# A change to a kernel

A Trainium2 kernel in Tile for eight cores. Each change is traced through the code before it is run; then its result is given, and at the end why.

## The inputs

From the reference program:

~~~python
kernel_name = 'mk_adj_preln_d1_adj_256_ff77d3'
def setup_float32(seed: int = 0):
    np.random.seed(seed)
    _w = jnp.asarray
    def _rec_inputs():
        import jax
        import jax.numpy as jnp
        _gk = jax.random.key(0)
        x = 7.22e-05 + 1 * jax.random.normal(jax.random.fold_in(_gk, 1), (64, 256, 256), jnp.float32)
        _a = jax.random.bernoulli(jax.random.fold_in(_gk, 2), 0.0625, (64, 256, 256))
        _a = jnp.logical_or(_a, jnp.swapaxes(_a, -1, -2))
        _a = jnp.logical_or(_a, jnp.eye(256, dtype=bool))
        _af = _a.astype(jnp.float32)
        adj = _af
        return x, adj
    x, adj = _rec_inputs()
    def _L0_gnn_setup():
        import jax, jax.numpy as jnp
        import numpy as np
        from jax import lax
        DIM = 256
        EPS = 1e-05
        def _bn(h, g, b, m, v):
            scale = g / jnp.sqrt(v + EPS)
            return h * scale[None, :, None] + (b - m * scale)[None, :, None]
        def _conv1d(h, w, pad):
            return lax.conv_general_dilated(h, w, window_strides=(1,), padding=[(pad, pad)], dimension_numbers=('NCH', 'OIH', 'NCH'))
        key = jax.random.key(0)
        ks = jax.random.split(key, 16)
        bs, n, d = (16, 2048, DIM)
        s = 0.05
        return {'x': jax.random.normal(ks[0], (bs, n, d), jnp.float32), 'mask': jnp.ones((bs, n, n), jnp.float32), 'w_se': jax.random.normal(ks[1], (3, d), jnp.float32) * s, 'b_se': jnp.zeros((3,), jnp.float32), 'conv1_w': jax.random.normal(ks[2], (d, d, 1), jnp.float32) * s, 'bn1_g': jnp.ones((d,), jnp.float32), 'bn1_b': jnp.zeros((d,), jnp.float32), 'bn1_m': jnp.zeros((d,), jnp.float32), 'bn1_v': jnp.ones((d,), jnp.float32), 'conv2_w': jax.random.normal(ks[3], (d, d, 17), jnp.float32) * s, 'bn2_g': jnp.ones((d,), jnp.float32), 'bn2_b': jnp.zeros((d,), jnp.float32), 'bn2_m': jnp.zeros((d,), jnp.float32), 'bn2_v': jnp.ones((d,), jnp.float32), 'w_msg': jax.random.normal(ks[4], (d, d), jnp.float32) * s, 'b_msg': jnp.zeros((d,), jnp.float32), 'w_ih': jax.random.normal(ks[5], (3 * d, 2 * d), jnp.float32) * s, 'b_ih': jnp.zeros((3 * d,), jnp.float32), 'w_hh': jax.random.normal(ks[6], (3 * d, d), jnp.float32) * s, 'b_hh': jnp.zeros((3 * d,), jnp.float32)}
    _L0_gnn_all = _L0_gnn_setup()
    _L0_gnn_in = {k: v for k, v in _L0_gnn_all.items() if k in ('w_se', 'b_se', 'conv1_w', 'bn1_g', 'bn1_b', 'bn1_m', 'bn1_v', 'conv2_w', 'bn2_g', 'bn2_b', 'bn2_m', 'bn2_v', 'w_msg', 'b_msg', 'w_ih', 'b_ih', 'w_hh', 'b_hh', )}
    del _L0_gnn_all
    return {
        "x": x,
        "adj": adj,
        "L0_gnn_w_se": _L0_gnn_in["w_se"],
        "L0_gnn_b_se": _L0_gnn_in["b_se"],
        "L0_gnn_conv1_w": _L0_gnn_in["conv1_w"],
        "L0_gnn_bn1_g": _L0_gnn_in["bn1_g"],
        "L0_gnn_bn1_b": _L0_gnn_in["bn1_b"],
        "L0_gnn_bn1_m": _L0_gnn_in["bn1_m"],
        "L0_gnn_bn1_v": _L0_gnn_in["bn1_v"],
        "L0_gnn_conv2_w": _L0_gnn_in["conv2_w"],
        "L0_gnn_bn2_g": _L0_gnn_in["bn2_g"],
        "L0_gnn_bn2_b": _L0_gnn_in["bn2_b"],
        "L0_gnn_bn2_m": _L0_gnn_in["bn2_m"],
        "L0_gnn_bn2_v": _L0_gnn_in["bn2_v"],
        "L0_gnn_w_msg": _L0_gnn_in["w_msg"],
        "L0_gnn_b_msg": _L0_gnn_in["b_msg"],
        "L0_gnn_w_ih": _L0_gnn_in["w_ih"],
        "L0_gnn_b_ih": _L0_gnn_in["b_ih"],
        "L0_gnn_w_hh": _L0_gnn_in["w_hh"],
        "L0_gnn_b_hh": _L0_gnn_in["b_hh"],
    }
def setup_inputs():
    return {k: jnp.asarray(v).astype(jnp.bfloat16) for k, v in setup_float32(0).items()}
~~~

## The kernel

This version passes the check below.

~~~python
import concourse.bass as bass
import concourse.tile as tile
from concourse import mybir
from concourse.masks import make_identity
from concourse.replica_groups import get_cc_xor_peer_info
BF = mybir.dt.bfloat16
F32 = mybir.dt.float32
ALU = mybir.AluOpType
ACTF = mybir.ActivationFunctionType
ALL = ("core_a", "core_b", "hbm")
EPS = 1e-5
def input_shard_spec():
    return {
        "x": (ALL, None, None),
        "adj": (ALL, None, None),
        "L0_gnn_conv2_w": (ALL, None, None),
    }
def kernel(tc, ins, outs):
    nc = tc.nc
    x, adj = ins["x"], ins["adj"]
    g = {k[len("L0_gnn_"):]: v for k, v in ins.items() if k.startswith("L0_gnn_")}
    out = outs[0]
    NP = 4
    from contextlib import ExitStack
    st = ExitStack()
    const = st.enter_context(tc.sbuf_pool(name="const", bufs=1))
    work = st.enter_context(tc.sbuf_pool(name="work", bufs=2))
    cst = ExitStack()
    psp = st.enter_context(tc.psum_pool(name="psp", bufs=8))
    conv = cst.enter_context(tc.sbuf_pool(name="conv", bufs=1))
    def ps(shape, dt=F32, name="ps"):
        return psp.tile(shape, dt, name=name, tag="ps")
    ev1 = const.tile([128, 256, 18], BF, name="ev1")
    ev2 = [conv.tile([128, 256, 24], BF, name="ev2%d" % i) for i in range(3)]
    pid = nc.sync.partition_id()
    ident = const.tile([128, 128], BF, name="ident")
    make_identity(nc, ident[:])
    xs = [const.tile([128, 4, 256], BF, name="xs%d" % j) for j in range(NP)]
    mk = [const.tile([128, 4, 256], BF, name="mk%d" % j) for j in range(NP)]
    def load_pair(eng, dst, src, j):
        eng.dma_start(out=dst[:].rearrange("k (b a) d -> k b (a d)", b=2), in_=src[2 * j:2 * j + 2].rearrange("b (k a) d -> k b (a d)", a=2))
    c2n = const.tile([96, 258, 17], BF, name="c2n", tag="c2n_xc")
    vb = const.tile([128, 2, 14], BF, name="vb")
    wse = const.tile([128, 2, 4], BF, name="wse")
    epsb = const.tile([128, 1], F32, name="epsb")
    junk = const.tile([128, 1], F32, name="junk")
    signs = const.tile([128, 2, 4], F32, name="signs")
    warm = const.tile([128, 512], BF, name="warm")
    wn1 = const.tile([128, 2, 256], BF, name="wn1")
    wnm = const.tile([128, 2, 256], BF, name="wnm")
    gn = const.tile([32, 3, 768], BF, name="gn")
    one0 = const.tile([128, 128], BF, name="one0")
    bmsg = const.tile([128, 256], BF, name="bmsg")
    bse = const.tile([128, 3], BF, name="bse")
    half = const.tile([128, 4], F32, name="half")
    c1 = conv.tile([128, 2, 2, 3, 8, 70], BF, name="c1")
    dT = conv.tile([128, 2, 2, 3, 8, 70], BF, name="dT")
    dS = conv.tile([128, 2, 2, 3, 8, 70], BF, name="dS")
    dD = conv.tile([128, 2, 2, 3, 8, 70], BF, name="dD")
    FG = const.tile([128, 8, 128], BF, name="FG")
    GT = const.tile([128, 8, 128], BF, name="GT")
    FT = const.tile([128, 8, 128], BF, name="FT")
    v = nc.vector
    v.memset(warm[:], 0.0)
    v.memset(one0[:], 0.0)
    v.memset(epsb[:], EPS)
    for i, c in enumerate((1.0, -1.0, 0.5, -0.5)):
        v.memset(signs[:, :, i:i + 1], c)
    v.memset(half[:], -0.5)
    def load_vec(eng, c, n):
        w = g[n][:].shape[0] // 256
        if w == 1:
            eng.dma_start(out=vb[:, :, c], in_=g[n][:].rearrange("(k p) -> p k", p=128))
        else:
            for q in range(w):
                eng.dma_start(out=vb[:, :, c + q], in_=g[n][256 * q:256 * q + 256].rearrange("(k p) -> p k", p=128))
    def load_filters(eng, j):
        to = c2n[32 * j:32 * j + 32].rearrange("p i t -> p (i t)")[:, 17 - 2 * j:17 - 2 * j + 256 * 17]
        eng.dma_start(out=to, in_=g["conv2_w"][:, :, :].rearrange("o i t -> o (i t)"))
    for b in range(2):
        nc.sync.dma_start(out=xs[0][:, 2 * b:2 * b + 2, :].rearrange("k a d -> k (a d)"), in_=x[b].rearrange("(k a) d -> k (a d)", a=2))
    load_filters(nc.sync, 0)
    load_pair(nc.sync, xs[1], x, 1)
    nc.sync.dma_start(out=wn1[:], in_=g["conv1_w"][:, :, 0].rearrange("(t p) i -> p t i", p=128))
    nc.sync.dma_start(out=wnm[:], in_=g["w_msg"][:, :].rearrange("(t p) i -> p t i", p=128))
    load_vec(nc.sync, 2, "bn1_m")
    load_vec(nc.sync, 1, "bn1_b")
    nc.sync.dma_start(out=bse[:], in_=g["b_se"][:].partition_broadcast(128))
    load_filters(nc.sync, 1)
    load_filters(nc.sync, 2)
    for i, n in enumerate(["bn2_g", "bn2_b", "bn2_m", "bn2_v"]):
        load_vec(nc.sync, 4 + i, n)
    load_pair(nc.sync, xs[2], x, 2)
    for lo, hi, n in ((0, 512, "w_ih"), (512, 768, "w_hh")):
        nc.sync.dma_start(out=gn[:, :, lo:hi], in_=g[n][:, :].rearrange("(g o) k -> o g k", g=3)[bass.ds(pid * 32, 32), :, :])
    load_pair(nc.sync, xs[3], x, 3)
    nc.sync.dma_start(out=bmsg[:], in_=g["b_msg"][:].partition_broadcast(128))
    load_vec(nc.sync, 8, "b_ih")
    load_vec(nc.sync, 11, "b_hh")
    load_pair(nc.sync, mk[0], adj, 0)
    load_pair(nc.sync, mk[1], adj, 1)
    load_pair(nc.sync, mk[2], adj, 2)
    load_pair(nc.sync, mk[3], adj, 3)
    cc = cst.enter_context(tc.collective(
        replica_groups=[list(range(8))],
        shared_outs=[ev1[:]] + [e[:] for e in ev2], sems=4))
    ET = mybir.EngineType
    order = ExitStack()
    order.enter_context(tc.manual_schedule(engines={ET.PE, ET.Activation, ET.DVE, ET.Pool}))
    pm1 = const.tile([32, 4, 32], BF, name="pm1")
    idb = ident[:32, :32].unsqueeze(1)
    nc.gpsimd.tensor_copy(pm1[:, 0:3, :], idb.to_broadcast([32, 3, 32]))
    nc.gpsimd.tensor_scalar(pm1[:, 3:4, :], idb, -1.0, None, ALU.mult)
    load_vec(nc.gpsimd, 3, "bn1_v")
    load_vec(nc.gpsimd, 0, "bn1_g")
    for c in range(3):
        nc.gpsimd.dma_start(out=wse[:, :, c], in_=g["w_se"][c, :].rearrange("(k p) -> p k", p=128))
    def keep_warm(n):
        pwarm = ps([128, 512], F32, "pwarm")
        for _ in range(n):
            nc.tensor.matmul(pwarm[:], lhsT=one0[:], rhs=warm[:], start=True, stop=True)
    for k in range(2):
        cm = c1[:, k].rearrange("p e x b q -> p (e x b) q")
        v.memset(cm[:, :, 0:2], 0.0)
        v.memset(cm[:, :, 66:70], 0.0)
    v.memset(one0[0:1, :], 1.0)
    pick = const.tile([96, 2, 4, 32], BF, name="pick")
    pk = nc.gpsimd
    pk.memset(pick[:], 0.0)
    for j in range(3):
        one = ident[32 * j:32 * j + 32, 32 * j:32 * j + 32].unsqueeze(1)
        to = pick[32 * j:32 * j + 32]
        lo, hi = ((0, 3), (1, 2), (1, 4))[j]
        pk.tensor_copy(to[:, 0, lo:hi, :], one.to_broadcast([32, hi - lo, 32]))
        if j == 1:
            pk.tensor_scalar(to[:, 0, 2:3, :], one, -1.0, None, ALU.mult)
    pk.tensor_scalar(pick[:, 1], pick[:, 0], -1.0, None, ALU.mult)
    def run(fs):
        for f in fs:
            f()
    LN = {}
    def ln_tiles(j):
        LN[j] = [work.tile(sh, F32, name=n) for sh, n in (([128, 4, 6], "stt"), ([128, 4, 2], "mv"), ([128, 4], "rs"), ([128, 4], "nb"))]
        LN[j].append(work.tile([128, 4, 256], BF, name="hp"))
    def ln_sums(j, ts=range(4)):
        for t in ts:
            v.bn_stats(LN[j][0][:, t, :], xs[j][:, t, :])
    def ln_moments(j):
        stt, mv, rs, nb, hp = LN[j]
        for t in range(4):
            v.bn_aggr(mv[:, t, :], stt[:, t, :])
    def ln_scale(j, act):
        stt, mv, rs, nb, hp = LN[j]
        if act:
            nc.scalar.activation(rs[:], mv[:, :, 1], ACTF.Sqrt, bias=epsb[:])
        else:
            v.tensor_scalar(rs[:], mv[:, :, 1], EPS, None, ALU.add)
            nc.gpsimd.tensor_tensor(rs[:], rs[:], half[:, 0:4], ALU.pow)
    def ln_shift(j):
        stt, mv, rs, nb, hp = LN[j]
        v.reciprocal(rs[:], rs[:])
        v.scalar_tensor_tensor(nb[:], mv[:, :, 0], -1.0, rs[:], ALU.mult, ALU.mult)
    def ln_rows(j, on):
        stt, mv, rs, nb, hp = LN[j]
        for t, e in on:
            if e is nc.scalar:
                e.activation(hp[:, t, :], xs[j][:, t, :], ACTF.Identity, scale=rs[:, t:t + 1], bias=nb[:, t:t + 1])
            else:
                e.tensor_scalar(hp[:, t, :], xs[j][:, t, :], mv[:, t, 0:1], rs[:, t:t + 1], ALU.subtract, ALU.mult)
    def ln_stats(j):
        ln_tiles(j)
        ln_sums(j)
        ln_moments(j)
        ln_scale(j, False)
    def ln_apply(j):
        ln_rows(j, [(t, v) for t in range(4)])
    hT = const.tile([128, 2, 2048], BF, name="hT")
    xn = const.tile([128, 2, 2048], BF, name="xn")
    xc = const.tile([128, 2, 8, 2, 128], BF, name="xc", tag="c2n_xc")
    def h_transpose(j, on=(0, 0)):
        evac = []
        for k in range(2):
            ph = ps([128, 4, 128], BF, "ph")
            for t in range(4):
                nc.tensor.transpose(ph[:, t, :], LN[j][4][:, t, k * 128:(k + 1) * 128], ident[:])
            dst, src = hT[:, k, 512 * j:512 * j + 512], ph[:].rearrange("p t q -> p (t q)")
            if on[k] == 0:
                evac.append(lambda dst=dst, src=src: nc.scalar.activation(dst, src, ACTF.Relu))
            else:
                evac.append(lambda dst=dst, src=src: v.tensor_scalar(dst, src, 0.0, None, ALU.max))
        return evac
    m2 = [conv.tile([128, 32, 2, 4, 3], BF, name="m2%d" % i) for i in range(3)]
    inc2 = []
    pcs = {}
    PLACE = ((slice(0, 3), slice(0, 3)), (slice(1, 3), slice(2, 4)), (slice(1, 4), slice(0, 3)))
    def conv_weights(X, ks=(0, 1)):
        for k in ks:
            pc = ps([128, 4, 3, 32], F32, "pc")
            terms = []
            for b in range(3):
                if X:
                    terms.append((b, slice(0, 4), 96, 6 * b, pick[:, 1]))
                t = 6 * b + (0, 1, -1)[X]
                if X and t >= 0:
                    rows = 64 if t + 4 > 16 else 96
                    terms.append((b, slice(0, 4), rows, t, pick[0:rows, 0]))
                else:
                    terms += [(b, to, 32, t + 2 * i, pm1[:, c, :]) for i, (to, c) in enumerate(PLACE) if t + 2 * i >= 0]
            for n, (b, to, rows, t, rhs) in enumerate(terms):
                nc.tensor.matmul(pc[:, to, b, :], lhsT=c2n[0:rows, 128 * k + 1:128 * k + 129, t], rhs=rhs,
                                 start=n == 0, stop=n == len(terms) - 1, skip_group_check=True)
            pcs[X, k] = pc
    def conv_weights_copy(X, ks=(0, 1), copy=nc.scalar.copy):
        for k in ks:
            copy(m2[X][:, :, k].rearrange("p o i b -> p (i b) o"), pcs[X, k][:].rearrange("p i b o -> p (i b) o"))
    def conv_weights_send(X):
        inc2.append(cc.remote_dma_broadcast_einops(ev2[X][:].rearrange("p (r o) f -> p r (o f)", r=8), m2[X][:].rearrange("p o k i b -> p (o k i b)"), remote_sem=cc.sems[1 + X], repeat="R p f -> S p R f"))
    vec = const.tile([128, 2, 14], F32, name="vec")
    s12 = const.tile([128, 2, 2], F32, name="s12")
    b12 = const.tile([128, 2, 2], F32, name="b12")
    b1, s1, b2, s2 = b12[:, :, 0:1], s12[:, :, 0:1], b12[:, :, 1:2], s12[:, :, 1:2]
    sv = const.tile([128, 2, 4], F32, name="sv")
    brz = const.tile([128, 2, 3], F32, name="brz")
    def vectors_scale(n):
        s, b, w = s12[:, :, n], b12[:, :, n], vb[:, :, 4 * n:4 * n + 4]
        return [lambda: v.reciprocal(s, s),
                lambda: v.tensor_tensor(s, s, w[:, :, 0], ALU.mult),
                lambda: v.tensor_tensor(b, s, w[:, :, 2], ALU.mult),
                lambda: v.tensor_tensor(b, w[:, :, 1], b, ALU.subtract)]
    def vectors_root(n):
        nc.scalar.activation(s12[:, :, n], vb[:, :, 4 * n + 3], ACTF.Sqrt, bias=epsb[:])
    def vectors_rest():
        v.tensor_tensor(sv[:], s2.to_broadcast([128, 2, 4]), signs[:], ALU.mult)
    w1t = const.tile([128, 2, 256], BF, name="w1t")
    wmt = const.tile([128, 2, 256], BF, name="wmt")
    def local_weights(wn, wt, copy):
        pw = ps([128, 2, 256], BF, "pw")
        for k in range(2):
            for o in range(2):
                nc.tensor.transpose(pw[:, k, o * 128:(o + 1) * 128], wn[:, o, k * 128:(k + 1) * 128], ident[:])
        return lambda: copy(wt[:], pw[:])
    m1 = const.tile([128, 32, 6, 3], BF, name="m1")
    inc1 = []
    def gate_weights():
        pg = ps([128, 6, 96], BF, "pg")
        for k in range(6):
            for q in range(3):
                nc.tensor.transpose(pg[:, k, 32 * q:32 * q + 32], gn[:, q, k * 128:(k + 1) * 128], ident[:32, :32])
        pcs["g"] = pg
    def gate_weights_send():
        pg = pcs["g"]
        nc.scalar.copy(m1[:].rearrange("p o k g -> p (k g) o"), pg[:].rearrange("p k (g o) -> p (k g) o", g=3))
        inc1.append(cc.remote_dma_broadcast_einops(ev1[:].rearrange("p (r o) f -> p r (o f)", r=8), m1[:].rearrange("p o k g -> p (o k g)"), remote_sem=cc.sems[0], repeat="R p f -> S p R f"))
    def conv1(j):
        jb = slice(2 * j, 2 * j + 2)
        evac = []
        p1s = [ps([128, 512], F32, "p1") for o in range(2)]
        ko = [(k, o) for k in range(2) for o in range(2)]
        for k, o in sorted(ko, key=lambda a: a[::-1]) if j else ko:
            nc.tensor.matmul(p1s[o][:], lhsT=w1t[:, k, o * 128:(o + 1) * 128], rhs=hT[:, k, 512 * j:512 * j + 512], start=k == 0, stop=k == 1)
        for o, p1 in enumerate(p1s):
            for e in range(2):
                evac.append(lambda o=o, e=e, p1=p1: nc.scalar.activation(
                    c1[:, o, e, 0:2, jb, 2:66], p1[:].rearrange("p (b a q e) -> p e a b q", e=2, a=2, b=2)[:, e], ACTF.Relu, bias=b1[:, o, :], scale=s1[:, o, :]))
        return evac
    CS, SS, DS, TS = (t[:].rearrange("p o e x b q -> p o e x (b q)") for t in (c1, dS, dD, dT))
    def sequence_sums(j, xs_=slice(0, 3), first=True):
        f = slice(140 * j, 140 * j + 139)
        f1 = slice(140 * j + 1, 140 * j + 140)
        cf = CS[:, :, :, :, 140 * j:140 * j + 140]
        ops = [lambda: v.tensor_tensor(cf[:, :, :, 2], cf[:, :, :, 0], cf[:, :, :, 1], ALU.add)] if first else []
        for e, fe in ((0, f), (1, f1)):
            ops.append(lambda e=e, fe=fe: v.tensor_tensor(SS[:, :, e, xs_, f], CS[:, :, 0, xs_, fe], CS[:, :, 1, xs_, f], ALU.add))
        return ops
    def sequence_taps(j, xs_=slice(0, 3)):
        f = slice(140 * j, 140 * j + 139)
        f1 = slice(140 * j + 1, 140 * j + 140)
        for e in range(2):
            nc.gpsimd.tensor_tensor(TS[:, :, e, xs_, f], CS[:, :, e, xs_, f], CS[:, :, e, xs_, f1], ALU.subtract)
    def sequence_differences(j, e, pairs=1):
        f = slice(140 * j, 140 * (j + pairs) - 1)
        f1 = slice(140 * j + 1, 140 * (j + pairs))
        if e == 0:
            v.tensor_tensor(DS[:, :, 0, :, f], CS[:, :, 1, :, f], CS[:, :, 0, :, f], ALU.subtract)
        else:
            v.tensor_tensor(DS[:, :, 1, :, f], CS[:, :, 0, :, f1], CS[:, :, 1, :, f], ALU.subtract)
    def sequences(j):
        run(sequence_sums(j, slice(2, 3)))
        sequence_taps(j, slice(2, 3))
        for e in range(2):
            sequence_differences(j, e)
        run(sequence_sums(j, slice(0, 2), False))
        sequence_taps(j, slice(0, 2))
    MS, SE = {}, {}
    sf = const.tile([128, 8, 3], F32, name="sf")
    bias = bmsg[:].unsqueeze(1).to_broadcast([128, 2, 256])
    def messages_bias(j, b):
        nc.gpsimd.tensor_tensor(MS[j][:, b], MS[j][:, b], bias, ALU.add)
    def messages_relu(j, b):
        nc.scalar.activation(MS[j][:, b], MS[j][:, b], ACTF.Relu)
    def messages(j, bs=(0, 1)):
        if j not in MS:
            MS[j] = work.tile([128, 2, 2, 256], BF, name="msg")
            SE[j] = ps([128, 4, 4], F32, "pse")
        msg, pse = MS[j], SE[j]
        evac = []
        for b in bs:
            b0 = 512 * j + 256 * b
            pm = ps([128, 2, 256], F32, "pm")
            for tt in range(2):
                for k in range(2):
                    lw = hT[:, k, b0 + 128 * tt:b0 + 128 * tt + 128]
                    nc.tensor.matmul(pm[:, tt, :], lhsT=lw, rhs=wmt[:, k, :], start=k == 0, stop=k == 1, skip_group_check=True)
            if j < 2:
                evac.append(lambda b=b, pm=pm: nc.scalar.copy(msg[:, b], pm[:]))
            else:
                evac.append(lambda b=b, pm=pm: (v.tensor_tensor(msg[:, b], pm[:], bias, ALU.add), messages_relu(j, b)))
        for b in bs:
            for tt in range(2):
                for k in range(2):
                    lw = hT[:, k, 512 * j + 256 * b + 128 * tt:512 * j + 256 * b + 128 * tt + 128]
                    nc.tensor.matmul(pse[:, 2 * b + tt, 0:3], lhsT=lw, rhs=wse[:, k, 0:3], start=k == 0, stop=k == 1)
        return evac
    def coordinates(j):
        pse = SE[j]
        v.tensor_tensor(sf[:, 4 * (j % 2):4 * (j % 2) + 4, :], pse[:, :, 0:3], bse[:].unsqueeze(1).to_broadcast([128, 4, 3]), ALU.add)
    s2t = const.tile([128, 8, 3], F32, name="s2t")
    sq = const.tile([128, 8, 1], F32, name="sq")
    def features():
        hi, lo = FG[:, :, 32:35], FG[:, :, 35:38]
        v.tensor_tensor(s2t[:], sf[:], sf[:], ALU.mult)
        v.tensor_copy(hi, sf[:])
        v.tensor_reduce(sq[:], s2t[:], mybir.AxisListType.X, ALU.add, negate=True)
        v.tensor_tensor(lo, sf[:], hi, ALU.subtract)
        v.tensor_copy(FG[:, :, 44:45], sq[:])
        v.tensor_scalar(FG[:, :, 0:3], hi, 2.0, None, ALU.mult)
        v.tensor_scalar(FG[:, :, 3:6], hi, 2.0, None, ALU.mult)
        v.tensor_tensor(FG[:, :, 45:46], sq[:], FG[:, :, 44:45], ALU.subtract)
        v.tensor_copy(FG[:, :, 38:44], FG[:, :, 32:38])
        v.tensor_scalar(FG[:, :, 6:9], lo, 2.0, None, ALU.mult)
        v.tensor_scalar(FG[:, :, 9:12], lo, 2.0, None, ALU.mult)
        return v.tensor_copy(FG[:, :, 14:16], FG[:, :, 44:46])
    def features_transpose():
        pf = ps([128, 8, 128], BF, "pf")
        for i in range(8):
            nc.tensor.transpose(pf[:, i, :], FG[:, i, :], ident[:])
        nc.scalar.copy(FT[:], pf[:])
        v.tensor_copy(GT[0:16], FT[32:48])
    AT = {}
    def attend(j, b):
        pmk = ps([128, 2, 256], BF, "pmk")
        for a in range(2):
            mv2 = mk[j][:, 2 * b + a, :].rearrange("n (k q) -> n q k", q=2)
            for tt in range(2):
                nc.tensor.transpose(pmk[:, tt, a * 128:(a + 1) * 128], mv2[:, tt, :], ident[:])
        pd = ps([128, 2, 256], F32, "pd")
        i = 4 * (j % 2) + 2 * b
        for tt in range(2):
            nc.tensor.matmul(pd[:, tt, :], lhsT=FT[:, i + tt, :], rhs=GT[:, i:i + 2, :], start=True, stop=True)
        ex = work.tile([128, 2, 256], BF, name="ex")
        at = work.tile([128, 2, 256], BF, name="at")
        nc.scalar.activation(ex[:], pd[:], ACTF.Exp)
        v.tensor_tensor(at[:], ex[:], pmk[:], ALU.mult)
        AT[j, b] = at
    def aggregate(j, b):
        px = ps([128, 2, 256], F32, "px")
        for o in range(2):
            for tt in range(2):
                nc.tensor.matmul(px[:, o, :], lhsT=MS[j][:, b, tt, o * 128:(o + 1) * 128], rhs=AT[j, b][:, tt, :], start=tt == 0, stop=tt == 1)
        nc.scalar.copy(xn[:, :, 512 * j + 256 * b:512 * j + 256 * b + 256], px[:])
    def gate_functions():
        nc.scalar.activation(junk[:], AT[3, 1][:, 0, 0:1], ACTF.Sigmoid)
    SEQ = {0: 2, 1: 1, 2: 0}
    SHIFT = {0: ((0, -2), (1, -1), (0, 1)), 1: ((1, -2), (0, 0), (1, 1))}
    def prod(X, i, o, gp):
        pp = ps([128, 256], F32, "pp%d" % i)
        d = (dT, dS, dD, dT)[i]
        for k in range(2):
            for b in range(3):
                e, sh = SHIFT[min(i, 1)][b]
                nc.tensor.matmul(pp[:].rearrange("p (b q) -> p b q", b=4), lhsT=ev2[X][:, 128 * o:128 * o + 128, (k * 4 + i) * 3 + b],
                                 rhs=d[:, k, e, SEQ[X], 4 * gp:4 * gp + 4, sh + 2:sh + 66], start=k == 0 and b == 0, stop=k == 1 and b == 2)
        return pp
    hv = hT[:].rearrange("p o (b a q e) -> p o b a q e", a=2, e=2, q=64)
    xv = xc[:].rearrange("p o b a (q e) -> p o b a q e", e=2)
    def conv2(gp):
        gb = slice(4 * gp, 4 * gp + 4)
        def stt_(o, out_, psum, si, in1):
            latest[0] = v.scalar_tensor_tensor(out_[:], psum[:], sv[:, o, si:si + 1], in1[:], ALU.mult, ALU.add).ins
        acc = [{n: conv.tile([128, 256], F32, name="acc%s%d" % (n, o)) for n in ("s", "M0", "M1")} for o in range(2)]
        for o in range(2):
            pp = prod(0, 1, o, gp)
            nc.scalar.activation(acc[o]["s"][:], pp[:], ACTF.Copy, scale=sv[:, o, 2:3])
            yield
        for o in range(2):
            pp = prod(0, 2, o, gp)
            stt_(o, acc[o]["M0"], pp, 2, acc[o]["s"])
            stt_(o, acc[o]["M1"], pp, 3, acc[o]["s"])
            yield
        for o in range(2):
            pp = prod(0, 0, o, gp)
            stt_(o, acc[o]["M0"], pp, 0, acc[o]["M0"])
            yield
            pp = prod(0, 3, o, gp)
            stt_(o, acc[o]["M1"], pp, 1, acc[o]["M1"])
            yield
        for X in (1, 2):
            a = X - 1
            for o in range(2):
                U = conv.tile([128, 256], F32, name="U", bufs=3)
                V = conv.tile([128, 256], F32, name="V", bufs=3)
                pp = prod(X, 1, o, gp)
                stt_(o, U, pp, 2, acc[o]["M0"])
                stt_(o, V, pp, 2, acc[o]["M1"])
                yield
                pp = prod(X, 2, o, gp)
                stt_(o, U, pp, 2, U)
                stt_(o, V, pp, 3, V)
                for c, W in ((0, U), (1, V)):
                    wv = W[:].rearrange("p (b q) -> p b q", b=4)
                    nc.gpsimd.tensor_tensor(wv, wv, hv[:, o, gb, a, :, c], ALU.add)
                yield
                for i, si, c, W in ((0, 0, 0, U), (3, 1, 1, V)):
                    pp = prod(X, i, o, gp)
                    stt_(o, W, pp, si, W)
                    nc.scalar.activation(xv[:, o, gb, a, :, c], W[:].rearrange("p (b q) -> p b q", b=4), ACTF.Relu, bias=b2[:, o, :])
                    yield
    keep_warm(7)
    ln_tiles(0)
    ln_tiles(1)
    ln_sums(0)
    ln_moments(0)
    ln_scale(0, True)
    conv_weights(0, (0,))
    ln_shift(0)
    ln_rows(0, [(0, v), (3, nc.scalar), (1, v), (2, v)])
    vectors_root(0)
    local_weights(wn1, w1t, nc.scalar.copy)()
    h0 = h_transpose(0, (1, 0))
    wm_copy = local_weights(wnm, wmt, v.tensor_copy)
    conv_weights(0, (1,))
    scale1 = vectors_scale(0)
    ln_sums(1, (0,))
    scale1.pop(0)()
    run(h0)
    scale1.pop(0)()
    wm_copy()
    run(scale1)
    ln_sums(1, (1, 2, 3))
    ln_moments(1)
    conv_weights_copy(0)
    conv_weights_send(0)
    pk.memset(FG[:], 0.0)
    pk.memset(FG[:, :, 12:14], 1.0)
    pk.memset(FG[:, :, 46:48], 1.0)
    pk.memset(GT[:], 0.0)
    p10 = conv1(0)
    run(p10[:2])
    ln_scale(1, True)
    p10[2]()
    ln_shift(1)
    ln_rows(1, [(0, v), (3, nc.scalar), (1, v), (2, v)])
    p10[3]()
    vectors_root(1)
    m0 = messages(0)
    run(m0)
    conv_weights(1, (0,))
    conv_weights_copy(1, (0,), v.tensor_copy)
    keep_warm(2)
    coordinates(0)
    h1 = h_transpose(1, (1, 1))
    run(h1)
    conv_weights(1, (1,))
    conv_weights_copy(1, (1,))
    p11 = conv1(1)
    scale2 = vectors_scale(1)
    for f in sequence_sums(0):
        f()
        scale2.pop(0)()
    sequence_taps(0)
    run(p11)
    sequence_differences(0, 0)
    run(scale2)
    vectors_rest()
    m1_ = messages(1)
    conv_weights(2)
    run(sequence_sums(1, slice(2, 3)))
    sequence_differences(1, 0)
    sequence_differences(0, 1, 2)
    run(sequence_sums(1, slice(0, 2), False))
    run(m1_)
    conv_weights_send(1)
    conv_weights_copy(2)
    sequence_taps(1, slice(2, 3))
    sequence_taps(1, slice(0, 2))
    conv_weights_send(2)
    nc.scalar.activation(junk[:], epsb[:], ACTF.Exp)
    coordinates(1)
    latest = [features().ins]
    order.close()
    order.enter_context(tc.manual_schedule(engines={ET.PE, ET.Pool}))
    def arrive(X):
        cc.wait_inc(cc.sems[1 + X], inc2[X], acquire=[ev2[X][:]])
    for X in range(3):
        arrive(X)
    def later(f, *a):
        with tc.issue_after(latest[0]):
            f(*a)
    def gate_biases():
        v.tensor_copy(vec[:, :, 8:14], vb[:, :, 8:14])
        v.tensor_tensor(brz[:], vec[:, :, 8:11], vec[:, :, 11:14], ALU.add)
    pieces = [
        None,
        lambda: later(ln_stats, 2),
        lambda: (messages_bias(0, 0), messages_bias(0, 1)),
        lambda: (gate_weights(), gate_weights_send(), messages_bias(1, 0)),
        lambda: (features_transpose(), messages_bias(1, 1)),
        lambda: (messages_relu(0, 0), messages_relu(0, 1)),
        None,
        lambda: (later(ln_stats, 3), messages_relu(1, 0)),
        None,
        lambda: (attend(0, 0), messages_relu(1, 1)),
        lambda: (attend(0, 1), later(ln_apply, 2)),
        None,
        None,
        lambda: (aggregate(0, 0), run(h_transpose(2))),
        lambda: (aggregate(0, 1), attend(1, 0), later(ln_apply, 3)),
        lambda: (run(conv1(2)), later(gate_biases)),
        lambda: (attend(1, 1), sequences(2)),
        lambda: (aggregate(1, 0), run(h_transpose(3))),
        lambda: run(conv1(3)),
        lambda: aggregate(1, 1),
        None,
        lambda: sequences(3),
        lambda: run(messages(2)),
        None,
        lambda: run(messages(3)),
        lambda: coordinates(2),
        lambda: (coordinates(3), features()),
        None,
        None,
        None,
        None,
        features_transpose,
        None,
        None,
        lambda: attend(2, 0),
        lambda: attend(2, 1),
        None,
        lambda: (aggregate(2, 0), attend(3, 0)),
        lambda: (aggregate(2, 1), attend(3, 1), gate_functions()),
        None,
        lambda: aggregate(3, 0),
        lambda: aggregate(3, 1),
    ]
    for gp in range(2):
        for _ in conv2(gp):
            piece = pieces.pop(0) if pieces else None
            if piece:
                piece()
    assert not pieces
    cc.wait_inc(cc.sems[0], inc1[0], acquire=[ev1[:]])
    cst.close()
    units = [(t, 2) for t in range(0, 12, 2)] + [(t, 1) for t in range(12, 16)]
    outp = st.enter_context(tc.sbuf_pool(name="outp", bufs=2, reuse_waits="tile"))
    ob = [outp.tile([128, 7, 256 * T], BF, name="ob%d" % i, bufs=1) for i, (t0, T) in enumerate(units)]
    cc = st.enter_context(tc.collective(replica_groups=[list(range(8))], shared_outs=[o[:] for o in ob], sems=len(units)))
    xf = xc[:].rearrange("p o b a q -> p o (b a q)")
    ov = out[:, :, :].rearrange("(r q) (k a) d -> k r q (a d)", q=8, a=2)
    def rows_of(ranks, batch, t, T):
        return ov[:, ranks, batch, 256 * t:256 * (t + T)]
    def wg(kt, gate, o):
        return ev1[:, 128 * o:128 * o + 128, kt * 3 + gate]
    def to_rank0(logical):
        return get_cc_xor_peer_info(logical, logical % 8)
    def send(i, om):
        t0, T = units[i]
        for arm in tc.SwitchCoreId([ET.Pool, ET.SP], n=128):
            rank = arm.logical % 8
            if rank:
                to = to_rank0(arm.logical)
                cc.remote_dma(ob[i][:, rank - 1, :], om[:].rearrange("p t d -> p (t d)"), remote_sem=cc.sems[i],
                              pid=to.peer_pid, routing_id=to.peer_routing_id, dma_engine_mask=to.peer_dma_mask)
            else:
                total = sum(bin(to_rank0(arm.logical + r).peer_dma_mask).count("1") for r in range(1, 8))
                if i == 0:
                    cc.wait_entry_barrier(synchronizes=[o[:] for o in ob])
                cc.wait_inc(cc.sems[i], total, acquire=[ob[i][:]])
                for t in range(t0, t0 + T, 2):
                    w = min(T, 2)
                    nc.sync.dma_start(out=rows_of(slice(1, 8), t // 2, t % 2, w), in_=ob[i][:, :, 256 * (t - t0):256 * (t - t0 + w)])
    order.close()
    order.enter_context(tc.manual_schedule(engines={ET.PE, ET.Activation, ET.DVE, ET.Pool, ET.SP}))
    late = []
    pos, oms = {}, {}
    GATE_KT = {"r": (0, (4, 5, 2, 3, 0, 1)), "hn": (2, (4, 5)), "in": (2, (2, 3, 0, 1)), "z": (1, (4, 5, 2, 3, 0, 1))}
    def gate_tiles(shape):
        return {n: outp.tile(shape, F32 if n == "t1" else BF, name="g" + n) for n in ("r", "z", "t1", "n", "d", "u")}
    def gate_mm(to, name, o, cs, between=None):
        gate, kts = GATE_KT[name]
        src = (xf[:, 0, cs], xf[:, 1, cs], xn[:, 0, cs], xn[:, 1, cs], hT[:, 0, cs], hT[:, 1, cs])
        for n, kt in enumerate(kts):
            if between and n == 3:
                between()
            nc.tensor.matmul(to, lhsT=wg(kt, gate, o), rhs=src[kt], start=n == 0, stop=n == len(kts) - 1)
    def finish_late(keep=0):
        while len(late) > keep:
            late.pop(0)()
    def gate_chunk(t0, o):
        cs = slice(128 * t0, 128 * t0 + 256)
        T = gate_tiles([128, 256])
        pr, phn, pin, pz = (ps([128, 256], F32, "p" + n) for n in ("r", "hn", "in", "z"))
        gate_mm(pr[:], "r", o, cs)
        nc.scalar.activation(T["r"][:], pr[:], ACTF.Sigmoid, bias=brz[:, o, 0:1])
        gate_mm(phn[:], "hn", o, cs)
        v.scalar_tensor_tensor(T["t1"][:], phn[:], vec[:, o, 13:14], T["r"][:], ALU.add, ALU.mult)
        gate_mm(pin[:], "in", o, cs)
        v.tensor_tensor(T["t1"][:], pin[:], T["t1"][:], ALU.add)
        nc.scalar.activation(T["n"][:], T["t1"][:], ACTF.Tanh, bias=vec[:, o, 10:11])
        gate_mm(pz[:], "z", o, cs)
        finish_late(1)
        v.tensor_tensor(T["d"][:], hT[:, o, cs], T["n"][:], ALU.subtract)
        nc.scalar.activation(T["z"][:], pz[:], ACTF.Sigmoid, bias=brz[:, o, 1:2])
        v.tensor_tensor(T["d"][:], T["d"][:], T["z"][:], ALU.mult)
        nc.gpsimd.tensor_tensor(T["u"][:], T["d"][:], T["n"][:], ALU.add)
        def finish():
            i = t0 // 2
            if i not in pos:
                pos[i] = ps([128, 2, 256], BF, "po")
            for t in range(2):
                nc.tensor.transpose(pos[i][:, t, o * 128:(o + 1) * 128], T["u"][:, 128 * t:128 * t + 128], ident[:])
            if o:
                finish_unit(i)
        late.append(finish)
    def gate_block(t, final):
        cs = slice(128 * t, 128 * t + 128)
        i = units.index((t, 1))
        T = gate_tiles([128, 2, 128])
        pr, phn = (ps([128, 2, 128], F32, "p" + k) for k in ("r", "hn"))
        pin, pz = {}, {}
        for o in range(2):
            gate_mm(pr[:, o], "r", o, cs)
        for o in range(2):
            nc.scalar.activation(T["r"][:, o], pr[:, o], ACTF.Sigmoid, bias=brz[:, o, 0:1])
            gate_mm(phn[:, o], "hn", o, cs)
        for o in range(2):
            v.scalar_tensor_tensor(T["t1"][:, o], phn[:, o], vec[:, o, 13:14], T["r"][:, o], ALU.add, ALU.mult)
        for o in range(2):
            pin[o] = ps([128, 128], F32, "pin")
            gate_mm(pin[o][:], "in", o, cs)
            pz[o] = ps([128, 128], F32, "pz")
            gate_mm(pz[o][:], "z", o, cs)
        for o in range(2):
            v.tensor_tensor(T["t1"][:, o], pin[o][:], T["t1"][:, o], ALU.add)
        for o in range(2):
            nc.scalar.activation(T["z"][:, o], pz[o][:], ACTF.Sigmoid, bias=brz[:, o, 1:2])
            nc.scalar.activation(T["n"][:, o], T["t1"][:, o], ACTF.Tanh, bias=vec[:, o, 10:11])
        if not final:
            finish_late()
            v.tensor_tensor(T["d"][:], hT[:, :, cs], T["n"][:], ALU.subtract)
            v.tensor_tensor(T["d"][:], T["d"][:], T["z"][:], ALU.mult)
            nc.gpsimd.tensor_tensor(T["u"][:], T["d"][:], T["n"][:], ALU.add)
            def finish():
                pos[i] = ps([128, 1, 256], BF, "po")
                for o in range(2):
                    nc.tensor.transpose(pos[i][:, 0, o * 128:(o + 1) * 128], T["u"][:, o], ident[:])
                finish_unit(i)
            late.append(finish)
            return
        def parts(o):
            v.tensor_scalar(T["u"][:, o], T["z"][:, o], -1.0, 1.0, ALU.mult, ALU.add)
            v.tensor_tensor(T["r"][:, o], T["z"][:, o], hT[:, o, cs], ALU.mult)
        def last_part(o):
            v.tensor_tensor(T["d"][:, o], T["u"][:, o], T["n"][:, o], ALU.mult)
        parts(0)
        finish_late()
        last_part(0)
        parts(1)
        last_part(1)
        pos[i] = [ps([128, 1, 128], F32, "po") for o in range(2)]
        for o in range(2):
            nc.tensor.matmul(pos[i][o][:, 0], lhsT=ident[:], rhs=xs[t // 4][:, t % 4, 128 * o:128 * o + 128], start=True, stop=False)
        for k in ("r", "d"):
            for o in range(2):
                nc.tensor.matmul(pos[i][o][:, 0], lhsT=T[k][:, o], rhs=ident[:], start=False, stop=k == "d")
        finish_unit(i)
    def finish_unit(i):
        u0, W = units[i]
        om = outp.tile([128, W, 256], BF, name="om%d" % i, bufs=1)
        if isinstance(pos[i], list):
            for copy, o in ((nc.scalar.copy, 0), (v.tensor_copy, 1)):
                copy(om[:, :, 128 * o:128 * o + 128], pos[i][o][:])
        else:
            v.tensor_tensor(om[:], pos[i][:], xs[u0 // 4][:, u0 % 4:u0 % 4 + W, :], ALU.add)
        if W > 1:
            dst = out[u0 // 2:u0 // 2 + W // 2].rearrange("b (k a) d -> k b (a d)", a=2)
            nc.sync.dma_start(out=dst, in_=om[:].rearrange("k (b a) d -> k b (a d)", a=2))
        else:
            last = u0 == 15
            (nc.scalar if last else nc.sync).dma_start(out=rows_of(0, u0 // 2, u0 % 2, 1), in_=om[:, 0, :])
        send(i, om)
    for t0 in range(0, 12, 2):
        for o in range(2):
            gate_chunk(t0, o)
    for t in range(12, 16):
        gate_block(t, t == 15)
    order.close()
    st.close()
~~~

## The check

Each version is built for the chip and then run in the instruction-level simulator with its race detector on. The run must end, and the outputs must be finite and agree with the reference within bounds. A version can fail by a data race, a semaphore race, a deadlock, NaN or inf, wrong values, a read of memory that it has not written, or a refusal by the build. The simulator fills memory that was never written with NaN and refuses most reads of bytes that still belong to an earlier tile. Tile gives a tile its slot at its first write; tiles of one tag take their slots in the order in which the code first writes them, while other ready work may be reordered; a deadlock over slots is found when the kernel is built.

## Change 1, to the kernel above

~~~diff
--- before.py
+++ after.py
@@ -327,25 +327,27 @@
     s2t = const.tile([128, 8, 3], F32, name="s2t")
     sq = const.tile([128, 8, 1], F32, name="sq")
     def features():
-        hi, lo = FG[:, :, 32:35], FG[:, :, 35:38]
+        hi, lo = FG[:, :, 64:67], FG[:, :, 67:70]
         v.tensor_tensor(s2t[:], sf[:], sf[:], ALU.mult)
         v.tensor_copy(hi, sf[:])
         v.tensor_reduce(sq[:], s2t[:], mybir.AxisListType.X, ALU.add, negate=True)
         v.tensor_tensor(lo, sf[:], hi, ALU.subtract)
-        v.tensor_copy(FG[:, :, 44:45], sq[:])
+        v.tensor_copy(FG[:, :, 76:77], sq[:])
         v.tensor_scalar(FG[:, :, 0:3], hi, 2.0, None, ALU.mult)
         v.tensor_scalar(FG[:, :, 3:6], hi, 2.0, None, ALU.mult)
-        v.tensor_tensor(FG[:, :, 45:46], sq[:], FG[:, :, 44:45], ALU.subtract)
-        v.tensor_copy(FG[:, :, 38:44], FG[:, :, 32:38])
+        v.tensor_tensor(FG[:, :, 77:78], sq[:], FG[:, :, 76:77], ALU.subtract)
+        v.tensor_copy(FG[:, :, 70:76], FG[:, :, 64:70])
         v.tensor_scalar(FG[:, :, 6:9], lo, 2.0, None, ALU.mult)
         v.tensor_scalar(FG[:, :, 9:12], lo, 2.0, None, ALU.mult)
-        return v.tensor_copy(FG[:, :, 14:16], FG[:, :, 44:46])
+        v.tensor_copy(FG[:, :, 14:16], FG[:, :, 76:78])
+        twice = FG[:].rearrange("p i (s c) -> p i s c", s=2)
+        return v.tensor_copy(twice[:, :, :, 32:48], twice[:, :, :, 0:16])
     def features_transpose():
         pf = ps([128, 8, 128], BF, "pf")
         for i in range(8):
             nc.tensor.transpose(pf[:, i, :], FG[:, i, :], ident[:])
         nc.scalar.copy(FT[:], pf[:])
-        v.tensor_copy(GT[0:16], FT[32:48])
+        v.tensor_copy(GT[0:64], FT[64:128])
     AT = {}
     def attend(j, b):
         pmk = ps([128, 2, 256], BF, "pmk")
@@ -356,7 +358,7 @@
         pd = ps([128, 2, 256], F32, "pd")
         i = 4 * (j % 2) + 2 * b
         for tt in range(2):
-            nc.tensor.matmul(pd[:, tt, :], lhsT=FT[:, i + tt, :], rhs=GT[:, i:i + 2, :], start=True, stop=True)
+            nc.tensor.matmul(pd[:, tt, :], lhsT=FT[32 * tt:32 * tt + 16, i + tt, :], rhs=GT[32 * tt:32 * tt + 16, i:i + 2, :], start=True, stop=True)
         ex = work.tile([128, 2, 256], BF, name="ex")
         at = work.tile([128, 2, 256], BF, name="at")
         nc.scalar.activation(ex[:], pd[:], ACTF.Exp)
@@ -452,8 +454,7 @@
     conv_weights_send(0)
     pk.memset(FG[:], 0.0)
     pk.memset(FG[:, :, 12:14], 1.0)
-    pk.memset(FG[:, :, 46:48], 1.0)
-    pk.memset(GT[:], 0.0)
+    pk.memset(FG[:, :, 78:80], 1.0)
     p10 = conv1(0)
     run(p10[:2])
     ln_scale(1, True)
@@ -528,8 +529,8 @@
         lambda: (run(conv1(2)), later(gate_biases)),
         lambda: (attend(1, 1), sequences(2)),
         lambda: (aggregate(1, 0), run(h_transpose(3))),
+        lambda: aggregate(1, 1),
         lambda: run(conv1(3)),
-        lambda: aggregate(1, 1),
         None,
         lambda: sequences(3),
         lambda: run(messages(2)),
~~~

### Trace

1. The diff, hunk by hunk.
 - `features`: the G block of `FG` moves from columns 32:48 to 64:80. A new last copy goes through `twice`, from columns 0:16 of each half to columns 32:48 of each half.
 - `features_transpose`: `GT[0:16] <- FT[32:48]` becomes `GT[0:64] <- FT[64:128]`.
 - `attend`: the `pd` matmul contracts over 16 partitions starting at `32 * tt`, not over 128. The PSUM tile `pd` keeps its shape `[128, 2, 256]` F32, tag "ps".
 - Set-up: the memset of ones moves from 46:48 to 78:80, and `pk.memset(GT[:], 0.0)` goes.
 - `pieces`: `aggregate(1, 1)` moves ahead of `run(conv1(3))`.

2. Columns of `FG` after `features`. `hi` is 64:67, `lo` is 67:70, 70:76 copies 64:70, and 76 and 77 hold the high and low parts of `sq`. Columns 78:80 hold 1.0. On the F side, 0:6 hold 2·hi twice, 6:12 hold 2·lo twice, 12:14 hold 1.0, and 14:16 copy 76:78. The pairs are column c with column 64+c: 2hi·hi, 2hi·lo, 2lo·hi, 2lo·lo, 1·sq, sq·1. Spelled out, F 0:3 meets hi, 3:6 meets lo, 6:9 meets 70:73 = hi, and 9:12 meets 73:76 = lo. Those are the same sixteen products as before, so the arithmetic closes.

3. The doubling copy. `rearrange("p i (s c) -> p i s c", s=2)` gives c = 64. For s=0 the copy is 0:16 to 32:48, and for s=1 it is 64:80 to 96:112. Sources and destinations are disjoint, so the warning on overlapping operands in a two-port mode does not apply. F now sits at 0 and 32, G at 64 and 96. Every source column is written by an earlier DVE line or by the Pool memsets, and Tile tracks those dependencies. `latest` takes the `.ins` of the new last copy, which is still a DVE instruction, so `issue_after` keeps its meaning.

4. Is anything in `GT` now read unwritten? The transposes of `FG[:, i, :]` fill all 128 partitions of `pf`, and `nc.scalar.copy(FT[:], pf[:])` fills all of `FT`. `GT[0:64]` takes partitions 64:128, so `GT` 0:16 and 32:48 both hold G. The matmuls read `GT[0:16]` and `GT[32:48]` only, both inside the written 0:64. Partitions 64:128 of `GT` stay unwritten and nothing reads them. The columns of `FG` between the blocks are zeros from `pk.memset(FG[:], 0.0)`. The copy has one SBUF input, so the rule on two inputs in different quadrants does not concern it. This closes.

5. Operand legality in `attend`. For tt=0, `FT[0:16, i, :]` is 16 partitions by 128 columns against `GT[0:16, i:i+2, :]`, which is 16 by 256. For tt=1 both start at partition 32, a permitted row start, and both operands share it. The output is `pd[:, tt, :]`, 128 partitions by 256 fp32. Shapes agree: i is 0, 2, 4, 6, so i+tt reaches 7 and i:i+2 reaches 8. No bound is exceeded.

6. Where do the two matmuls run and write? With K=16 at partition 0 the first occupies row group 0 (rows 0:32). With K=16 at partition 32 the second occupies row group 1 (rows 32:64). They are adjacent on PE: `for tt in range(2): nc.tensor.matmul(pd[:, tt, :], lhsT=FT[32 * tt:32 * tt + 16, ...], ...)`. The output `pd` is 2·256·4 = 2048 bytes per partition, exactly one bank. tt=0 writes bytes 0:1024, tt=1 writes bytes 1024:2048, and both cover all four quadrants.

7. Does something hold the second matmul until the first has drained? The Trainium skill's tensor-engine page states that tiles in distinct row groups run concurrently, with starts about 4 ns apart, while one such matmul streams 256 columns. Completing in program order does not keep the write streams apart: both write the same bank in the same cycles. The PSUM page says that different row tiles cannot access one bank at the same time, that software must keep them apart, and that two TensorE writes from different row tiles of one tiling mode into one bank × quadrant raise the collision at four or more fp32 columns. Here there are 256.

8. Might Tile insert an ordering? Two instructions on TensorE get only queue order for a shared bank, and row tiles are the named exception to that being enough. The code adds no semaphore, no manual dependency and no intervening instruction between tt=0 and tt=1. `manual_schedule` on PE fixes the issue order only. Disjoint columns do not help, since the conflict is by bank. The suspicion stands: a bank conflict that nothing orders.

9. Is the hazard new? Before, both matmuls contracted over all 128 partitions, occupying every row group, so the second could not run beside the first. In `conv_weights`, `lhsT=c2n[0:rows, ...]` always starts at partition 0 with 32, 64 or 96 rows, so the row groups of neighbours overlap at group 0. The gate transposes use `ident[:32, :32]` with `gn` of 32 partitions, also always row 0. No other printed place puts disjoint row groups into one bank.

10. How often does it run? `attend` is called eight times, j=0..3 and b=0,1. The first is `attend(0, 0)`, in the piece after `messages_relu(1, 0)`; the last is `attend(3, 1)`. Each call issues the pair back to back. Between them only the weight load for row group 1 stands, which the engine may pull ahead because the row groups differ.

11. `start=True` on both. The second clears the written bits of the whole bank, including those of tt=0. Each is a one-matmul group with nothing to accumulate, and the data stays. Values alone would be right.

12. The moved piece. `attend(1, 1)` stands two pieces before `aggregate(1, 1)` in the new order, with `aggregate(1, 0)` and `h_transpose(3)` between. `AT[1, 1]` and `MS[1]` exist, `messages_relu(1, 1)` was issued much earlier, and `at` with two slots is next taken by `attend(2, 0)`, far later. `px` is evacuated by its own scalar copy, and `conv1(3)` still precedes `sequences(3)`. The list keeps its length, so `assert not pieces` is unaffected. No cycle appears.

13. Weighing. The feature layout, the doubled copy, the removed memset and the reorder all close. What remains is the pair of `pd` matmuls: disjoint row groups 0 and 1, adjacent on PE, one bank, same quadrants, nothing between them. It arises on every call whatever the schedule, and first at `attend(0, 0)`. The forecast is a PSUM bank conflict reported as a data race; the residual doubt is whether the detector models concurrent row tiles, in which case the values would be correct.

Verdict before the run: it fails with a data race (chance of passing: 15 in 100).

### Result

The version failed with a data race.

~~~text
concourse.bass_interp.WorkerRaceCondition: Worker process crashed during simulation: 1 (exit code 1), 6 (exit code 1), 7 (exit code 1)
Worker 1 raised bass_rust.PsumBankConflict: PSUM bank conflict (core 0): PE WRITE(pd_657) and the earlier PE WRITE(pd_657) both use PSUM bank 2, partitions 0-31, and nothing orders them: the earlier instruction is PE instruction #416 and engine PE is only synchronized with PE instructions through #358. PSUM collision: two Tensor Engine matmuls from different row tiles (stationary operands at SBUF partitions 0 and 32, tiling mode 32x128) write the same PSUM bank quadrant (partitions 0-127 and 0-127) without ordering. The PE array runs different row tiles of one tiling mode concurrently; on trn2 [cut]
Prior Instruction I-658 :  PE Matmult wait:S[DVE_88]>=95 out=[dt.float32@pd_657_set:[[512, 128], [1, 256]]] in=[dt.bfloat16@GT_144_set:[[1024, 16], [1, 256]], dt.bfloat16@FT_145_set:[[1024, 16], [1, 128]]] start_tensor_calc=True stop_tensor_calc=True tile_size=(32, 128) tile_position=(0, 0) ldweights=False  layer=timed_kernel
Current Instruction I-659 :  PE Matmult out=[dt.float32@pd_657_set+256:[[512, 128], [1, 256]]] in=[dt.bfloat16@GT_144_set+32768:[[1024, 16], [1, 256]], dt.bfloat16@FT_145_set+32896:[[1024, 16], [1, 128]]] start_tensor_calc=True stop_tensor_calc=True tile_size=(32, 128) tile_position=(32, 0) ldweights=False  update:S[PE_88]+=6 layer=timed_kernel
Prior Instruction Traceback:
File "kernel.py", line 561, in kernel
piece()
File "kernel.py", line 523, in <lambda>
lambda: (attend(0, 0), messages_relu(1, 1)),
File "kernel.py", line 361, in attend
nc.tensor.matmul(pd[:, tt, :], lhsT=FT[32 * tt:32 * tt + 16, i + tt, :], rhs=GT[32 * tt:32 * tt + 16, i:i + 2, :], start=True, stop=True)
Current Instruction Tra
~~~

## Trying a fix

Step 8 of the trace found this fault. I-658 and I-659 are its tt=0 and tt=1 matmuls in `attend(0, 0)`, at `tile_position` (0, 0) and (32, 0), both writing `pd_657` in bank 2. Each row tile needs its own PSUM tile.

~~~diff
--- before.py
+++ after.py
@@ -356,11 +356,12 @@
             for tt in range(2):
                 nc.tensor.transpose(pmk[:, tt, a * 128:(a + 1) * 128], mv2[:, tt, :], ident[:])
-        pd = ps([128, 2, 256], F32, "pd")
+        pds = [ps([128, 256], F32, "pd") for tt in range(2)]
         i = 4 * (j % 2) + 2 * b
         for tt in range(2):
-            nc.tensor.matmul(pd[:, tt, :], lhsT=FT[32 * tt:32 * tt + 16, i + tt, :], rhs=GT[32 * tt:32 * tt + 16, i:i + 2, :], start=True, stop=True)
+            nc.tensor.matmul(pds[tt][:], lhsT=FT[32 * tt:32 * tt + 16, i + tt, :], rhs=GT[32 * tt:32 * tt + 16, i:i + 2, :], start=True, stop=True)
         ex = work.tile([128, 2, 256], BF, name="ex")
         at = work.tile([128, 2, 256], BF, name="at")
-        nc.scalar.activation(ex[:], pd[:], ACTF.Exp)
+        for tt in range(2):
+            nc.scalar.activation(ex[:, tt, :], pds[tt][:], ACTF.Exp)
         v.tensor_tensor(at[:], ex[:], pmk[:], ALU.mult)
         AT[j, b] = at
~~~

Both `pd` tiles are live together, so they take different slots of tag "ps", each one whole bank, and the row tiles no longer share a bank. `attend` now takes three of the eight slots instead of two. Each is released by its own Exp or by the multiply with `pmk`, neither of which needs a later PE instruction, so no slot cycle is expected. The PSUM total is unchanged. The remaining risk is a fault hidden behind the first. Chance of passing: 90 in 100.

The patched version passed the check.

The pass confirms that separate PSUM tiles remove the bank conflict; the patched version was not run on a chip. The patch cures the fault and adds no order between the two row tiles, so they may still overlap and the whole change is kept. What it gives up is one more "ps" slot per `attend` call and a single Exp, now split in two. The printed code shows no other place to mend.

## Why change 1 failed

The rule is on the Trainium skill's PSUM page: row tiles of one tiling mode run concurrently and may not write one bank × quadrant together; PSUM_COLLISION was measured on trn2 at four or more fp32 columns per matmul, and here there are 256, so a chip would be affected too. Before the change, `FT[:, i + tt, :]` used all 128 rows, a single row tile. Not run on a chip.

The trace in hindsight. The forecast was right. Step 7 decided it, joining step 6's row groups 0 and 1 and the 2048-byte `pd` to the rule on row tiles; step 8 found nothing that orders the pair.

Step 10 is false in a detail: it puts `attend(0, 0)` "in the piece after `messages_relu(1, 0)`", but a `None` piece stands between, so it is two pieces later. Its count of eight calls and its first call hold, and the traceback names `attend(0, 0)`.

The result settles step 13's doubt about whether the detector models concurrent row tiles. The pass of the patched version, whose edits leave the feature layout and piece order alone, agrees with steps 2 to 4 and 12.

To carry over. Giving each row tile its own PSUM tile is enough.
